# A change to a kernel

A Trainium2 kernel in raw Bass. Each change is traced through the code before it is run; then its result is given, and at the end why.

## The inputs

From the reference program:

~~~python
kernel_name = 'mk_adaln_d1_jaxref_r8_867e32'
_drawn_inputs = setup_inputs
def setup_inputs(seed: int=0):
    np.random.seed(seed)
    _w = jnp.asarray
    def _L0_attn_setup():
        import jax, jax.numpy as jnp
        import numpy as np
        import math
        D_MODEL = 128
        NUM_HEADS = 16
        D_K = D_MODEL // NUM_HEADS
        B, S = (2, 256)
        def _linear_weight(key, out_f, in_f):
            return jax.random.normal(key, (out_f, in_f), jnp.float32) * math.sqrt(2.0 / in_f)
        key = jax.random.key(seed)
        ks = jax.random.split(key, 5)
        x = jax.random.normal(ks[0], (B, S, D_MODEL), jnp.float32)
        return {'x': x, 'Wq': _linear_weight(ks[1], D_MODEL, D_MODEL), 'bq': jnp.zeros((D_MODEL,), jnp.float32), 'Wk': _linear_weight(ks[2], D_MODEL, D_MODEL), 'bk': jnp.zeros((D_MODEL,), jnp.float32), 'Wv': _linear_weight(ks[3], D_MODEL, D_MODEL), 'bv': jnp.zeros((D_MODEL,), jnp.float32), 'Wo': _linear_weight(ks[4], D_MODEL, D_MODEL), 'bo': jnp.zeros((D_MODEL,), jnp.float32)}
    _L0_attn_in = _L0_attn_setup()
    def _L0_ffn_setup():
        import jax, jax.numpy as jnp
        import numpy as np
        B, T, E = (2, 256, 128)
        NEXP, TOPK, INTER = (8, 2, 176)
        key = jax.random.key(seed)
        ks = jax.random.split(key, 5)
        s = 0.02
        return {'x': jax.random.normal(ks[0], (B, T, E), dtype=jnp.float32), 'gate_w': jax.random.normal(ks[1], (NEXP, E), dtype=jnp.float32) * s, 'wg': jax.random.normal(ks[2], (NEXP, INTER, E), dtype=jnp.float32) * s, 'wu': jax.random.normal(ks[3], (NEXP, INTER, E), dtype=jnp.float32) * s, 'wd': jax.random.normal(ks[4], (NEXP, E, INTER), dtype=jnp.float32) * s}
    _L0_ffn_in = _L0_ffn_setup()
    _L0_c = _w((lambda *s: np.random.randn(*s).astype(np.float32) * 0.05)(16, 128))
    _L0_wmod = _w((lambda *s: np.random.randn(*s).astype(np.float32) * 0.05)(128, 6 * 128) * 128 ** (-0.5))
    _d = {'L0_attn_x': _L0_attn_in['x'], 'L0_attn_Wq': _L0_attn_in['Wq'], 'L0_attn_bq': _L0_attn_in['bq'], 'L0_attn_Wk': _L0_attn_in['Wk'], 'L0_attn_bk': _L0_attn_in['bk'], 'L0_attn_Wv': _L0_attn_in['Wv'], 'L0_attn_bv': _L0_attn_in['bv'], 'L0_attn_Wo': _L0_attn_in['Wo'], 'L0_attn_bo': _L0_attn_in['bo'], 'L0_ffn_gate_w': _L0_ffn_in['gate_w'], 'L0_ffn_wg': _L0_ffn_in['wg'], 'L0_ffn_wu': _L0_ffn_in['wu'], 'L0_ffn_wd': _L0_ffn_in['wd'], 'L0_c': _L0_c, 'L0_wmod': _L0_wmod}
    _x0 = _d['L0_attn_x']
    _d['L0_attn_x'] = jax.random.normal(jax.random.fold_in(jax.random.key(seed), 1), (16, 512, 128), dtype=_x0.dtype)
    del _x0
    return _d
def setup_inputs(seed=0):
    import zlib
    import numpy as np
    out = dict(_drawn_inputs(seed))
    spreads = {'L0_attn_bq': (0.0, 0.687),
     'L0_attn_bk': (0.0, 0.8),
     'L0_attn_bv': (0.0, 0.1),
     'L0_attn_bo': (0.0, 0.327)}
    factors = {'L0_ffn_gate_w': 8.0, 'L0_ffn_wg': 8.0, 'L0_ffn_wu': 8.0, 'L0_ffn_wd': 8.0}
    for name, (base, spread) in spreads.items():
        noise = np.random.default_rng([zlib.crc32(name.encode()), seed]).standard_normal(out[name].shape)
        drawn = base * np.exp(spread * noise) if base else spread * noise
        out[name] = jnp.asarray(drawn.astype(out[name].dtype))
    for name, factor in factors.items():
        out[name] = (out[name] * factor).astype(out[name].dtype)
    return out
~~~

## The kernel

This version passes the check below. Parts that the changes do not touch are left out, as marked.

~~~python
import math
from contextlib import ExitStack
import concourse.bass as bass
import numpy as np
from concourse import mybir
F32 = mybir.dt.float32
BF16 = mybir.dt.bfloat16
I32 = mybir.dt.int32
U32 = mybir.dt.uint32
ALU = mybir.AluOpType
ACT = mybir.ActivationFunctionType
AX = mybir.AxisListType
P = 128
NB, S, D = 16, 512, 128
NH, DK = 16, 8
NE, INTER = 8, 176
QT = S // P
# ... lines 18 to 21 left out
EPS = 1e-5
SCALE = 1.0 / math.sqrt(DK)
PAIRS = NH // 2
# ... lines 25 to 27 left out
TERMS = 6
SIDE = 64
STACK = TERMS * DK
SHIFT = SIDE - 2
# ... lines 32 to 38 left out
STEPS = NH * QT // 2
# ... lines 40 to 48 left out
BLANKS = 2 * NSB * NE
# ... lines 50 to 57 left out
ROW_C, ROW_S, ROW_KEEP, ROW_AT, ROW_BASE, ROW_G = (sum((D, D, 1, 1, NE)[:i]) for i in range(6))
ROW_N = ROW_G + D
MAP_TILE, MAP_TRI, MAP_THR, MAP_FILL, MAP_N = (sum((TILES, NE * NE, FULL, NSB * NE)[:i]) for i in range(5))
MAP_STEPS = 14
ROOT_SEED = float(0x5F3759DF)
LATE = ([(NB, k) for k in range(GROUP, NH)] + [(NB + 1, 2), None, None, None, (NB + 1, 3), None]
        + [(NB + 1, k) for k in range(6, 12)] + [None, (NB + 2, 2)])
LATE_PAIRS = 2
COUNT_AT = (NB - 1, 0)
MAP_BURST = 3
LN_STEPS, ROUTE_STEPS, PLACE_STEPS = 12, 17, 10
def lin(f, n, d):
    if d is None:
        return f(n)
    assert f(n + 4) - f(n + 2) == f(n + 2) - f(n)
    return d * (f(n + 2) - f(n)) + f(n)
def wait(eng, sem, f, n, d):
    v = lin(f, n, d)
    if not isinstance(v, int) or v > 0:
        eng.wait_ge(sem, v)
def batch_of(n, d):
    return n if d is None else d * 2 + n
def along(eng, sem, f, q, d):
    v = f(q) if d is None else d * (f(q + 1) - f(q)) + f(q)
# ... lines 82 to 99 left out
def adaln_block(nc, x, Wq, bq, Wk, bk, Wv, bv, Wo, bo, gate_w, wg, wu, wd, c, wmod,
                ident_c, tri_c, rank_c, slots_c, map_c, place_c, out):
    with ExitStack() as ctx:
        def sb(name, shape, dt=F32):
            return ctx.enter_context(nc.sbuf_tensor(name, shape, dt))
        def sem(name):
            return ctx.enter_context(nc.semaphore(name))
        q_parts_d = nc.dram_tensor("q_parts_d", [NB, TERMS, P, S], BF16, kind="Internal").ap()
        k_parts_d = nc.dram_tensor("k_parts_d", [NB, TERMS, P, S], BF16, kind="Internal").ap()
# ... lines 109 to 119 left out
        place = sb("place", [P, 2 * QT + BLANKS])
# ... lines 121 to 151 left out
        q_st = [sb(f"q_st{i}", [P, PAIRS, S], BF16) for i in range(2)]
        k_st = [sb(f"k_st{i}", [P, PAIRS, S], BF16) for i in range(2)]
# ... lines 154 to 169 left out
        o_s = [sb(f"o_s{i}", [P, QT, GROUP, DK + 1]) for i in range(2)]
        o_rs = [sb(f"o_rs{i}", [P, QT, GROUP]) for i in range(2)]
        o_n = sb("o_n", [P, QT, NH, DK])
        o_t = sb("o_t", [P, S])
        z = sb("z", [P, S])
        x_r = sb("x_r", [P, QT, D])
        prm_t = sb("prm_t", [P, PRM])
        x1_s = sb("x1_s", [P, QT, D])
        st_b = sb("st_b", [P, QT, 6])
        mv_b = sb("mv_b", [P, QT, 2])
        ln2 = sb("ln2", [P, 4, QT])
        row = [sb(f"row{i}", [P, ROW_G]) for i in range(2)]
        h2 = [sb(f"h2_{i}", [P, 2, QT, XW]) for i in range(2)]
        h2_t = sb("h2_t", [P, S])
        route = sb("route", [P, 5, QT, NE])
        chosen = sb("chosen", [P, 2, QT, NE])
        top = sb("top", [P, 4, QT])
        odds = sb("odds", [P, 3, QT])
        either = sb("either", [P, QT, NE], BF16)
        before = sb("before", [P, NE], BF16)
# ... lines 190 to 216 left out
        def stack(st):
            return st[:, :, :].rearrange("p j s -> p (j s)").bitcast(F32)
        x_in = [stack((q_st[0], k_st[0])[i % 2])[:, XW * (i // 2):XW * (i // 2 + 1)] for i in range(SLOTS)]
        part = parts(map_area[:, :])
        tile_row = part(NPAIR * PADDED)[0:1].bitcast(I32).rearrange("p (q m) -> p q m", m=PADDED)
        tile_expert = part(NPAIR * PADDED)[0:1].bitcast(I32).rearrange("p (q m) -> p q m", m=PADDED)
        fill_row = part(NSB * NE)[0:1].bitcast(I32)
# ... lines 224 to 232 left out
        y_last = y_last + [stack((q_st[1], k_st[1])[i // 2])[:, 2 * S * (i % 2):2 * S * (i % 2 + 1)] for i in range(SBB - len(y_last))]
# ... lines 234 to 239 left out
        x_all_loaded = [sem(f"x_all_loaded{i}") for i in range(4)]
        ffn_loaded = sem("ffn_loaded")
        c_ready = sem("c_ready")
        setup_filled = sem("setup_filled")
        setup_drained = sem("setup_drained")
        fills_done = sem("fills_done")
        stacks_cleared = sem("stacks_cleared")
        ones_ready = sem("ones_ready")
        one_ready = sem("one_ready")
        ones_stacked = sem("ones_stacked")
        dve_step = sem("dve_step")
        prm_ready = sem("prm_ready")
        prm_stored = sem("prm_stored")
        xa_loaded = sem("xa_loaded")
        xn_ready = sem("xn_ready")
        misc_filled = sem("misc_filled")
        misc_drained = sem("misc_drained")
        pool_step = sem("pool_step")
        split_ready = sem("split_ready")
        parts_stored = [sem(f"{kind}_parts_stored") for kind in "qk"]
        stack_ready = sem("stack_ready")
# ... lines 261 to 265 left out
        st_ready = sem("st_ready")
        exps_done = sem("exps_done")
        pv_ready = sem("pv_ready")
        pv_taken = sem("pv_taken")
        o_rs_ready = sem("o_rs_ready")
        o_ready = sem("o_ready")
        xr_loaded = sem("xr_loaded")
        x1_stats = sem("x1_stats")
        stats_ready = sem("stats_ready")
        x1_stored = sem("x1_stored")
        row_stored = sem("row_stored")
        row_loaded = [sem(f"row_loaded{i}") for i in range(2)]
        blank_stored = sem("blank_stored")
        ln_step = sem("ln_step")
        ln2_step = sem("ln2_step")
        h2_ready = sem("h2_ready")
        route_step = sem("route_step")
        odds_ready = sem("odds_ready")
        scattered = sem("scattered")
        place_step = sem("place_step")
        rows_ready = sem("rows_ready")
        counts_summed = sem("counts_summed")
        counts_taken = sem("counts_taken")
        map_step = sem("map_step")
# ... lines 290 to 319 left out
        def gated(eng, y, gate):
            y, n = y.rearrange("p (t d) -> p t d", d=D), y.shape[1] // D
            return eng.tensor_tensor(y, y, gate.unsqueeze(1).to_broadcast([P, n, D]), ALU.mult)
        LAST_BY_POOL = (1, 4)
        def last_sum(eng, i):
            y = y_last[i][:, 0:S]
            eng.wait_ge(last_loaded[i], 48)
            eng.tensor_tensor(y, y, y_last[i][:, S:2 * S], ALU.add).then_inc(last_step[i], 1)
# ... lines 328 to 331 left out
            eng.tensor_tensor(y, y, x1_last[i], ALU.add).then_inc(last_step[i], 1)
        @block.sync
        def _(sp):
# ... lines 335 to 356 left out
            load_const(place[:, :], place_c, more_loaded)
# ... lines 358 to 365 left out
            for i in range(2):
                for side in range(2):
                    r0 = SIDE * side + SHIFT
                    sp.dma_start(k_st[i][r0:r0 + 2, :, :], ones_rows.unsqueeze(1).to_broadcast([2, PAIRS, S])
                                 ).then_inc(ones_stacked, 16)
            def store_prm(batches):
                sp.dma_start(prm_d.rearrange("b p k -> p b k")[:, batches], prm[:, batches, :]).then_inc(prm_stored, 16)
            def load_x_a(n, d):
# ... lines 374 to 379 stand in the diff
                b = batch_of(n, d)
                sp.dma_start(x_r[:, :, :], x[b].rearrange("(t p) d -> p t d", p=P)).then_inc(xr_loaded, 16)
                sp.dma_start(prm_t[:, :], prm_d[b]).then_inc(xr_loaded, 16)
            def stack_shift(b, g, d):
                wait(sp, shift_ready, lambda b: NG * b + g + 1, b, d)
                for part, rows in enumerate((shift_h, shift_l)):
                    sp.dma_start(q_st[b % 2][SHIFT + part:SIDE + SHIFT + part + 1:SIDE, 2 * g:2 * g + 2, :],
                                 rows[g % 2][:, :]).then_inc(shift_stacked, 16)
            def store_parts(i, n, d):
                b = batch_of(n, d)
                parts, dram = ((q_parts, q_parts_d), (k_parts, k_parts_d))[i]
                wait(sp, split_ready, lambda n: 2 * n + i + 1, n, d)
# ... lines 392 to 408 stand in the diff
                sp.dma_start(x1_d[b].rearrange("(t p) d -> p t d", p=P), x1_s[:, :, :]).then_inc(x1_stored, 16)
            def load_row(n, d):
                wait(sp, place_step, lambda n: PLACE_STEPS * (n - 1), n, d)
                b = batch_of(n, d)
                sp.dma_start(row[n % 2][:, :], row_d[bass.ds(b, 1), 0:ROW_G].to_broadcast([P, ROW_G])
                             ).then_inc(row_loaded[n % 2], 16)
            def values(table, high):
                return nc.values_load_multi_w_load_instructions(
                    table, engines=[mybir.EngineType.SP], min_val=0, max_val=high,
                    skip_runtime_bounds_check_because="a place within its expert's region, or behind its last row")[1]
            def fill(i):
                sp.wait_ge(map_step, MAP_STEPS * i + 2)
                for e in range(0, NE, 4):
                    n = NE * i + e
# ... lines 423 to 435 stand in the diff
                    load_x_r(b - 1, d)
                if 0 <= b < NB:
                    stack_shift(b, 2, d)
                if 0 <= b < NB:
                    stack_shift(b, 3, d)
                if 0 <= b - 1 < NB:
# ... lines 442 to 447 left out
                if b + 2 < NB:
                    store_parts(0, b + 2, d)
            sp.wait_ge(prm_ready, 2)
            store_prm(slice(0, EARLY))
            store_parts(0, 0, None)
# ... lines 453 to 477 left out
            def results(n, d, v):
                return ys_d[bass.ds(n * S + v * NB * S if d is None else d * (2 * S) + (n * S + v * NB * S), S), :
# ... lines 480 to 482 left out
            def load_sums(j, q, d):
                along(sp, out_stored[j], lambda q: 16 * (q - LAG), q, d)
                n = 2 * (q - LAG) + j
                b = n if d is None else d * 2 + n
# ... lines 487 to 489 left out
                sp.dma_start(gate_l[j], row_d[bass.ds(b, 1), ROW_G:ROW_N].to_broadcast([P, D])).then_inc(sums_loaded[j], 16)
            def store_out(j, q, d):
                along(sp, sum_step[j], lambda q: 6 * (q - LAG + 1), q, d)
                n = 2 * (q - LAG) + j
                b = n if d is None else d * 2 + n
                sp.dma_start(out[b].rearrange("(t p) d -> p t d", p=P), by_tile(y_sum[j][:, 0:S])).then_inc(out_stored[j], 16)
            def pair(q, d=None):
                for m in range(PAIR):
# ... lines 498 to 505 left out
                    if q >= LAG and m in LOAD_AT:
                        load_sums(LOAD_AT.index(m), q, d)
                    if q >= LAG and m >= PAIR - 2:
                        store_out(m - (PAIR - 2), q, d)
            def rows_of(q, m, d):
                place_q = slice(q, q + 1) if d is None else bass.ds(d + q, 1)
                return values(tile_row[:, place_q, m:m + 4].rearrange("p q m -> p (q m)"), X_ROWS - P)
            LOAD_AT = [SLOTS - AHEAD, SLOTS - AHEAD + 1]
            STORE_X1_AT = divmod(LATE.index((NB, 10)) + 2, PAIR)
# ... lines 515 to 534 left out
            sp.dma_start(gate_last.rearrange("p (b d) -> p b d", d=D),
                         row_d[NB - SBB:NB, ROW_G:ROW_N].unsqueeze(0).to_broadcast([P, SBB, D])).then_inc(gates_loaded, 16)
# ... lines 537 to 554 left out
        def _(pe):
# ... lines 556 to 586 left out
            def misc_step(kind, n, g, d):
# ... lines 588 to 618 left out
                elif kind == "h2T":
                    wait(pe, h2_ready, lambda n: n + 1, n, d)
# ... lines 621 to 629 left out
                elif kind == "where":
                    wait(pe, route_step, lambda n: ROUTE_STEPS * n + 12, n, d)
                    wait(pe, place_step, lambda n: PLACE_STEPS * n, n, d)
                    pe.matmul(misc[:, 0:QT * NE], trib[:, :], either[:, :, :].rearrange("p t e -> p (t e)"), start=True, stop=False)
                    for t in range(QT - 1):
                        pe.matmul(misc[:, NE * (t + 1):QT * NE], onesb[:, :],
                                  either[:, t:t + 1, :].to_broadcast([P, QT - 1 - t, NE]), start=False, stop=False)
                    mm = pe.matmul(misc[:, 0:QT * NE], onesb[:, :], before[:, :].unsqueeze(1).to_broadcast([P, QT, NE]),
# ... lines 638 to 647 left out
            def slot(b, k, d=None):
# ... lines 649 to 652 left out
                    for half in range(2):
                        t, step = 2 * (hh % 2) + half, 2 * k + half
                        if looks:
                            if k == 8 and half == 0:
                                wait(pe, stack_ready, lambda b: 16 * STACK_DMAS * (b + 2), b, d)
                            wait(pe, maxes_done, lambda b: STEPS * b + step + AHEAD_STEPS - 1, b, d)
                            for side in range(2):
                                rows = slice(SIDE * side, SIDE * side + SHIFT)
                                mm = pe.matmul(ps[:, 2 * half + side, :], q_st[bs % 2][rows, js, P * t:P * (t + 1)],
                                               k_st[bs % 2][rows, js, :], start=True, stop=True)
                            mm.then_inc(scores_ready, 1)
                        if exps:
                            if hh == 0 and half == 0:
                                wait(pe, shift_stacked, lambda b: 32 * (NG * b + g + 1), b, d)
                            wait(pe, exps_done, lambda b: STEPS * b + step, b, d)
                            for side in range(2):
                                rows = slice(SIDE * side, SIDE * side + SHIFT + 2)
                                mm = pe.matmul(ps[:, 2 * EXP_AREA + side, :], k_st[b % 2][rows, j, P * t:P * (t + 1)],
                                               q_st[b % 2][rows, j, :], start=True, stop=True)
                            mm.then_inc(st_ready, 1)
# ... lines 673 to 713 left out
            pe.wait_ge(exps_done, STEPS * NB)
# ... lines 715 to 741 left out
            def pair(q, d=None):
                experts = {}
                def read_experts(m, back=0):
                    place_q = slice(q - back, q - back + 1) if d is None else bass.ds(d + (q - back), 1)
                    experts.update(zip(range(m - back * PAIR, min(m + 4, PAIR) - back * PAIR), nc.values_load_multi_w_load_instructions(
                        tile_expert[:, place_q, m:m + 4].rearrange("p q m -> p (q m)"),
                        engines=[mybir.EngineType.PE], min_val=0, max_val=NE - 1,
                        skip_runtime_bounds_check_because="a count of at most NE experts, limited to NE - 1")[1]))
# ... lines 750 to 782 left out
        def _(act):
            act.wait_ge(consts_loaded, 16 * N_CONSTS)
            act.activation(c_silu[:, :], c_nat[:, :], ACT.Silu).then_inc(c_ready, 1)
            act.copy(b_perm[:, :].rearrange("p (h e j) -> p j h e", h=2, e=DK),
                     b_nat[0:2, :].rearrange("p (j h e) -> p j h e", h=2, e=DK)).then_inc(c_ready, 1)
            act.wait_ge(setup_filled, SETUP_W + 1)
            bank = ps[:, SETUP_W % 2, :]
            for i in range(2):
                act.copy(w_t[:, i, :].rearrange("p (h e j) -> p j h e", h=2, e=DK),
                         bank[:, P * i:P * (i + 1)].rearrange("p (j h e) -> p j h e", h=2, e=DK))
# ... lines 793 to 822 left out
            def misc_drain(kind, n, d):
# ... lines 824 to 830 left out
                elif kind == "v":
                    wait(act, pv_ready, lambda n: NG * (n - 1), n, d)
                    ins = act.copy(v_aug[n % 2][:, :, :, 0:DK], misc.rearrange("p (t h e) -> p t h e", t=QT, e=DK))
# ... lines 834 to 841 left out
            def group_drain(kind, n, g, d):
# ... lines 843 to 846 left out
                else:
                    wait(act, o_ready, lambda n: NG * n + g - 1, n, d)
                    ins = act.copy(o_s[g % 2][:, :, :, :],
                                   misc.rearrange("p (t i e) -> p t i e", t=QT, i=GROUP)[:, :, :, 0:DK + 1])
                ins.then_inc(misc_drained, 1)
            def slot(b, k, d=None):
                    g, hh = divmod(k, GROUP)
                    s = NG * b + g
                    for half in range(2):
                        t, step = 2 * (hh % 2) + half, 2 * k + half
                        if 0 <= s < NS:
                            pair_at = 2 * (hh // 2)
                            wait(act, st_ready, lambda b: STEPS * b + step + 1, b, d)
# ... lines 860 to 871 left out
                    if k == 10 and 0 <= b - 2 < NB:
                        wait(act, route_step, lambda b: ROUTE_STEPS * (b - 2) + 14, b, d)
                        wait(act, place_step, lambda b: PLACE_STEPS * (b - 2), b, d)
# ... lines 875 to 921 left out
        def _(dve):
# ... lines 923 to 927 left out
            def inverse_root(step, v, y, t):
                step(dve.tensor_scalar(y.bitcast(I32), v.bitcast(I32), -0.5, ROOT_SEED, ALU.mult, ALU.add))
                for _ in range(3):
                    step(dve.scalar_tensor_tensor(t, y, -0.5, y, ALU.mult, ALU.mult))
                    step(dve.tensor_tensor(t, t, v, ALU.mult))
                    step(dve.scalar_tensor_tensor(y, t, 1.5, y, ALU.add, ALU.mult))
            settled(dve.memset(before[:, :], 0.0))
            def moments(quarters):
# ... lines 936 to 945 left out
                settled(dve.tensor_scalar(rs4[:, 0, tiles], mv[:, tiles, 1], EPS, None, ALU.add))
                inverse_root(settled, rs4[:, 0, tiles], rs4[:, 1, tiles], rs4[:, 2, tiles])
                rstd = rs4[:, 1, tiles].rearrange("p (b t) -> p b t", t=QT)
                settled(dve.tensor_copy(prm[:, batches, RSTD:RSTD + QT], rstd))
                return dve.scalar_tensor_tensor(prm[:, batches, NMR:NMR + QT],
                                                mv[:, tiles, 0].rearrange("p (b t) -> p b t", t=QT), -1.0, rstd, ALU.mult, ALU.mult)
            def away_from_zero(gate, scratch, to):
                sign, size, neg = scratch
                settled(dve.tensor_scalar(sign, gate, 0.0, 2.0, ALU.is_ge, ALU.mult))
                settled(dve.tensor_scalar(sign, sign, -1.0, None, ALU.add))
                settled(dve.tensor_scalar(neg, gate, -1.0, None, ALU.mult))
                settled(dve.tensor_tensor(size, neg, gate, ALU.max))
                settled(dve.tensor_scalar(size, size, 0.25, None, ALU.max))
                return dve.tensor_tensor(to, sign, size, ALU.mult)
# ... lines 960 to 962 left out
            dve.tensor_scalar(prm[:, :, CA], mod[:, 1, :], 1.0, None, ALU.add).then_inc(prm_ready, 1)
            settled(away_from_zero(mod[:, 2, :], (gtmp[:, i, :] for i in range(3)), prm[:, :, GA]))
            dve.tensor_scalar(prm[:, :, GABO], prm[:, :, GA], bias[:, 3:4], None, ALU.mult).then_inc(prm_ready, 1)
# ... lines 966 to 968 left out
            settled(dve.tensor_scalar(row_s[:, ROW_C:ROW_C + D], mod_r[:, 1, :], 1.0, None, ALU.add))
            away_from_zero(mod_r[:, 2, :], (gtmp_r[:, i, :] for i in range(3)), row_s[:, ROW_G:ROW_N]).then_inc(prm_ready, 1)
            dve.wait_ge(more_loaded, 16 * N_MORE)
            def invert_sums(n, g, d):
                wait(dve, misc_drained, lambda n: at["o", NG * n + g] + 1, n, d)
                wait(dve, o_ready, lambda n: NG * n + g - 1, n, d)
                dve.reciprocal(o_rs[g % 2][:, :, :], o_s[g % 2][:, :, :, DK]).then_inc(o_rs_ready, 1)
            def take_x1(n, d):
# ... lines 977 to 979 left out
                wait(dve, h2_ready, lambda n: n, n, d)
                dve.tensor_tensor(x1_s[:, :, :].rearrange("p t d -> p (t d)"), misc,
                                  x_r[:, :, :].rearrange("p t d -> p (t d)"), ALU.add).then_inc(misc_drained, 1)
            def wide(v):
                return v.unsqueeze(2).to_broadcast([P, QT, NE])
            def router_step(i, n, d):
# ... lines 986 to 988 left out
                if 2 <= i <= 14:
                    wait(dve, route_step, lambda n: ROUTE_STEPS * n + i - 1, n, d)
                if i == 0:
                    wait(dve, misc_filled, lambda n: at["score", n] + 1, n, d)
                    wait(dve, route_step, lambda n: ROUTE_STEPS * n, n, d)
                    dve.tensor_copy(scores.rearrange("p t e -> p (t e)"), misc[:, 0:QT * NE]).then_inc(misc_drained, 1)
                elif i == 18:
                    wait(dve, misc_filled, lambda n: at["where", n] + 1, n, d)
                    wait(dve, row_loaded[n % 2], lambda n: 16 * (n // 2 + 1), n, d)
                    dve.tensor_tensor(place_all, misc[:, 0:QT * NE].rearrange("p (t e) -> p t e", e=NE),
                                      row[n % 2][:, ROW_BASE:ROW_G].unsqueeze(1).to_broadcast([P, QT, NE]), ALU.add
                                      ).then_inc(misc_drained, 1)
                else:
# ... lines 1002 to 1007 left out
                    elif i in (3, 9):
                        ins = dve.tensor_tensor(tmp, eq, rank[:, :, :], ALU.mult)
                    elif i in (4, 10):
                        ins = dve.tensor_reduce(first_rank, tmp, AX.X, ALU.max)
                    elif i in (5, 11):
                        if i == 5:
                            wait(dve, place_step, lambda n: PLACE_STEPS * n, n, d)
                        ins = dve.tensor_tensor(one_hot if i == 5 else two_hot, tmp, wide(first_rank), ALU.is_equal)
                    elif i == 6:
                        ins = dve.scalar_tensor_tensor(left, one_hot, -3.0e38, scores, ALU.mult, ALU.add)
                    elif i == 12:
                        ins = dve.tensor_tensor(either[:, :, :], one_hot, two_hot, ALU.add)
                    elif i == 13:
                        ins = dve.tensor_reduce(chosen_n[:, :], either[:, :, :].rearrange("p t e -> p e t"), AX.X, ALU.add)
                    elif i == 14:
                        ins = dve.tensor_tensor(margin, second, best, ALU.subtract)
                    elif i == 15:
                        ins = dve.tensor_copy(chosen_all[:, batch_of(n, d) if d is None else bass.ds(batch_of(n, d), 1), :],
                                              chosen_n[:, :])
                    elif i == 16:
                        wait(dve, odds_ready, lambda n: n + 1, n, d)
                        ins = dve.tensor_scalar(odds[:, 1, :], odds[:, 0, :], 1.0, None, ALU.add)
                    elif i == 17:
                        wait(dve, route_step, lambda n: ROUTE_STEPS * n + 16, n, d)
                        ins = dve.reciprocal(odds[:, 2, :], odds[:, 1, :])
                    ins.then_inc(route_step, 1)
            def norm_step(i, n, d):
                v, y, nmr, t = (ln2[:, j, :] for j in range(4))
                if i == 0:
                    wait(dve, stats_ready, lambda n: n + 1, n, d)
                    wait(dve, h2_ready, lambda n: n, n, d)
                    ins = dve.tensor_scalar(v, mv_b[:, :, 1], EPS, None, ALU.add)
                else:
                    wait(dve, ln_step, lambda n: LN_STEPS * n + i, n, d)
                    if i == 1:
                        ins = dve.tensor_scalar(y.bitcast(I32), v.bitcast(I32), -0.5, ROOT_SEED, ALU.mult, ALU.add)
                    elif i == LN_STEPS - 1:
                        ins = dve.scalar_tensor_tensor(nmr, mv_b[:, :, 0], -1.0, y, ALU.mult, ALU.mult)
                    elif i % 3 == 2:
                        ins = dve.scalar_tensor_tensor(t, y, -0.5, y, ALU.mult, ALU.mult)
                    elif i % 3 == 0:
                        ins = dve.tensor_tensor(t, t, v, ALU.mult)
                    else:
                        ins = dve.scalar_tensor_tensor(y, t, 1.5, y, ALU.add, ALU.mult)
                ins.then_inc(ln_step, 1)
            BATCH_TILES = NH * QT
            STATS_AT = 11
            AGGR_AT = QT * (STATS_AT + 1)
            NORM_AT = [AGGR_AT + 2 + i for i in range(LN_STEPS)]
            ROUTER_AT = ([BATCH_TILES + 27 + i for i in range(16)] + [BATCH_TILES + 46, BATCH_TILES + 47]
                         + [2 * BATCH_TILES + 11])
            def later_steps(b, spot, d):
                for lag in (1, 2, 3):
                    n, place = b - lag, BATCH_TILES * (lag - 1) + spot
                    if 0 <= n < NB:
                        if place in NORM_AT:
                            norm_step(NORM_AT.index(place), n, d)
                        if place in ROUTER_AT:
                            router_step(ROUTER_AT.index(place), n, d)
            def slot(b, k, d=None):
                    g, hh = divmod(k, GROUP)
                    s = NG * b + g
                    looks = 0 <= s + 2 < NS
                    for t in range(QT):
                        spot = QT * k + t
                        if 0 <= b - 1 < NB:
                            if k == STATS_AT and t == 0:
                                wait(dve, misc_drained, lambda b: at["x1", b - 1] + 1, b, d)
                                wait(dve, stats_ready, lambda b: b - 1, b, d)
                            if spot == AGGR_AT:
                                wait(dve, x1_stats, lambda b: 4 * b, b, d)
                                wait(dve, ln_step, lambda b: LN_STEPS * (b - 1), b, d)
                        if looks and t % 2 == 0:
                            step, tile = 2 * k + t // 2, 2 * (hh % 2) + t // 2
                            area = step % 2
                            if hh == 0 and t == 0 and s >= 0:
                                wait(dve, misc_filled, lambda b: at["shift", NG * b + g] + 1, b, d)
                            wait(dve, scores_ready, lambda b: STEPS * b + step + AHEAD_STEPS + 1, b, d)
                            dve.tensor_reduce(maxes[g % 2][:, :, hh // 2, tile:tile + 1], ps[:, 2 * area:2 * area + 2, :],
                                              AX.X, ALU.max).then_inc(maxes_done, 1)
                        other = (misc_at(b, k, 0) if t == 2 else misc_at(b, k - 1, 1) if t == 0 and k else None)
                        if other and other[0] == "x1":
# ... lines 1090 to 1092 left out
                        if 0 <= b - 1 < NB:
                            if k == STATS_AT:
                                dve.bn_stats(st_b[:, t, :], x1_s[:, t, :]).then_inc(x1_stats, 1)
                            if spot == AGGR_AT:
                                for i in range(QT):
                                    ins = dve.bn_aggr(mv_b[:, i, :], st_b[:, i, :])
                                ins.then_inc(stats_ready, 1)
# ... lines 1100 to 1103 left out
            def make_map(s, i):
                if i == 0:
                    dve.wait_ge(route_step, ROUTE_STEPS * SBB * (s + 1))
                    ins = dve.tensor_reduce(counts, chosen_all[:, SBB * s:SBB * (s + 1), :].rearrange("p b e -> p e b"), AX.X, ALU.add)
                else:
                    dve.wait_ge(map_step, MAP_STEPS * s + i)
                if i == 1:
# ... lines 1111 to 1118 left out
                    ins = dve.tensor_tensor(fill_row[:, NE * s:NE * (s + 1)], count,
                                            maps[:, MAP_FILL + NE * s:MAP_FILL + NE * (s + 1)], ALU.add)
                elif i == 2:
                    ins = dve.tensor_tensor(needs, count.unsqueeze(2).to_broadcast([1, NE, FULL]),
                                            maps[:, MAP_THR:MAP_FILL].unsqueeze(1).to_broadcast([1, NE, FULL]), ALU.is_gt)
                elif i == 3:
                    ins = dve.tensor_reduce(need, needs, AX.X, ALU.add)
                elif i == 4:
                    ins = dve.tensor_tensor(uptos, need.unsqueeze(1).to_broadcast([1, NE, NE]),
                                            maps[:, MAP_TRI:MAP_THR].rearrange("p (e f) -> p e f", f=NE), ALU.mult)
                elif i == 5:
                    ins = dve.tensor_reduce(upto, uptos, AX.X, ALU.add)
                elif i == 6:
                    ins = dve.tensor_tensor(done, upto.unsqueeze(1).to_broadcast([1, TILES, NE]),
                                            maps[:, MAP_TILE:MAP_TRI].unsqueeze(2).to_broadcast([1, TILES, NE]), ALU.is_le)
                elif i == 7:
                    ins = dve.tensor_reduce(owner, done, AX.X, ALU.add)
                elif i == 8:
                    ins = dve.tensor_tensor(done, done, need.unsqueeze(1).to_broadcast([1, TILES, NE]), ALU.mult)
                elif i == 9:
                    ins = dve.tensor_reduce(start, done, AX.X, ALU.add)
                elif i == 10:
                    ins = dve.tensor_tensor(start, maps[:, MAP_TILE:MAP_TRI], start, ALU.subtract)
                elif i == 11:
                    ins = dve.scalar_tensor_tensor(start, owner, float(REGION), start, ALU.mult, ALU.add)
                elif i in (12, 13):
                    table, v, ops = ((tile_row, start, (float(s * REGIONS * REGION), float(P), ALU.add, ALU.mult)),
# ... lines 1146 to 1164 left out
            def sum_part(j, i, q, d):
# ... lines 1166 to 1172 left out
                if op == 0:
                    ins = dve.tensor_tensor(y, y, y_sum[j][:, S + half * S // 2:S + (half + 1) * S // 2], ALU.add)
                elif op == 1:
                    ins = gated(dve, y, gate_l[j])
                else:
                    ins = dve.tensor_tensor(y, y, x1_l[j][:, own], ALU.add)
                ins.then_inc(sum_step[j], 1)
            SUM_AT = [PAIR - 8, PAIR - 7]
            def pair(q, d=None):
                for m in range(PAIR):
# ... lines 1183 to 1187 left out
                    if i < NTILE:
                        along(dve, silu_done, lambda q: PAIR * q + m + 1, q, d)
                        along(dve, hidt_ready, lambda q: PAIR * q + m - 1, q, d)
                        dve.tensor_tensor(hid[m % 2], silu[m % 2], ps[:, GU_BANK + m % 2, INTER:2 * INTER], ALU.mult
# ... lines 1192 to 1212 left out
            pair(NPAIR)
            for i in range(SBB):
                if i not in LAST_BY_POOL:
                    last_sum(dve, i)
        @block.gpsimd
        def _(pool):
            pool.memset(ones_rows, 1.0).then_inc(ones_ready, 1)
            pool.memset(one[:, :], 1.0).then_inc(one_ready, 1)
            pool.memset(blank[:, :], 0.0).then_inc(one_ready, 1)
            pool.wait_ge(one_ready, 2)
            for i in range(2):
                pool.memset(v_aug[i][:, :, :, DK + 1:VW], 0.0).then_inc(fills_done, 1)
                pool.memset(v_aug[i][:, :, :, DK:DK + 1], 1.0).then_inc(fills_done, 1)
            for st in q_st + k_st:
                pool.memset(stack(st), 0.0).then_inc(stacks_cleared, 1)
            pool.wait_ge(consts_loaded, 16 * N_CONSTS)
            pool.memset(ones[:, :], 1.0).then_inc(fills_done, 1)
            pool.memset(onesb[:, :], 1.0).then_inc(fills_done, 1)
            pool.wait_ge(more_loaded, 16 * N_MORE)
            pool.tensor_copy(trib[:, :], tri[:, :]).then_inc(fills_done, 1)
            pool.tensor_copy(blank[:, XW - 1:].bitcast(U32), place[:, 2 * QT:]).then_inc(one_ready, 1)
            pool.tensor_copy(place_u[:, :], place[:, 0:2 * QT]).then_inc(one_ready, 1)
            def split(kind, n, d):
# ... lines 1236 to 1238 left out
                wait(pool, parts_stored[i], lambda n: 48 * n, n, d)
                pool.tensor_tensor(parts[:, high, :], full[:, :], one[:, :].to_broadcast([P, S]), ALU.mult).then_inc(pool_step, 1)
                wait(pool, pool_step, lambda n: 6 * n + 3 * i + 1, n, d)
                pool.tensor_tensor(parts[:, mid, :], full[:, :], parts[:, high, :], ALU.subtract).then_inc(pool_step, 1)
                wait(pool, split_ready, lambda n: 2 * n + i, n, d)
                pool.tensor_tensor(rest[:, :], full[:, :], parts[:, high, :], ALU.subtract).then_inc(pool_step, 1)
                wait(pool, pool_step, lambda n: 6 * n + 3 * i + 3, n, d)
                pool.tensor_tensor(parts[:, low, :], rest[:, :], parts[:, mid, :], ALU.subtract).then_inc(split_ready, 1)
            def second_norm(n, d):
                rstd, nmr = (ln2[:, v, :].unsqueeze(2).to_broadcast([P, QT, D]) for v in (1, 2))
                scale, shift_by = (row[n % 2][:, c0:c0 + D].unsqueeze(1).to_broadcast([P, QT, D]) for c0 in (ROW_C, ROW_S))
                to, again = (h2[n % 2][:, v, :, 0:D] for v in range(2))
                wait(pool, row_loaded[n % 2], lambda n: 16 * (n // 2 + 1), n, d)
                wait(pool, scattered, lambda n: 16 * 2 * QT * (n - 1), n, d)
                wait(pool, ln_step, lambda n: LN_STEPS * (n + 1), n, d)
                pool.tensor_tensor(to, x1_s[:, :, :], rstd, ALU.mult).then_inc(ln2_step, 1)
                wait(pool, ln2_step, lambda n: 3 * n + 1, n, d)
                pool.tensor_tensor(to, to, nmr, ALU.add).then_inc(ln2_step, 1)
                wait(pool, ln2_step, lambda n: 3 * n + 2, n, d)
                pool.tensor_tensor(to, to, scale, ALU.mult).then_inc(ln2_step, 1)
                wait(pool, ln2_step, lambda n: 3 * n + 3, n, d)
                pool.tensor_tensor(again, to, shift_by, ALU.add)
                pool.tensor_tensor(to, to, shift_by, ALU.add).then_inc(h2_ready, 1)
            def split_shift(n, g, d):
                wait(pool, misc_drained, lambda n: at["shift", NG * n + g] + 1, n, d)
                wait(pool, shift_stacked, lambda n: 32 * (NG * n + g - 1), n, d)
                pool.tensor_tensor(shift_h[g % 2][:, :], shift_n[g % 2][:, :], one[0:4 * QT, :].to_broadcast([4 * QT, P]),
                                   ALU.mult).then_inc(shift_high, 1)
                wait(pool, shift_high, lambda n: NG * n + g + 1, n, d)
                pool.tensor_tensor(shift_l[g % 2][:, :], shift_n[g % 2][:, :], shift_h[g % 2][:, :], ALU.subtract
                                   ).then_inc(shift_ready, 1)
            def divide_o(n, g, d):
                wait(pool, o_rs_ready, lambda n: NG * n + g + 1, n, d)
                pool.tensor_tensor(o_n[:, :, GROUP * g:GROUP * (g + 1), :], o_s[g % 2][:, :, :, 0:DK],
                                   o_rs[g % 2][:, :, :].unsqueeze(3).to_broadcast([P, QT, GROUP, DK]), ALU.mult
                                   ).then_inc(o_ready, 1)
            def place_rows(n, d):
                weight, result_at = h2[n % 2][:, :, :, D], h2[n % 2][:, :, :, D + 1].bitcast(U32)
                done = lambda i: wait(pool, place_step, lambda n: PLACE_STEPS * n + i, n, d)
                wait(pool, misc_drained, lambda n: at["where", n] + 1, n, d)
                pool.tensor_tensor(spread[:, :, :].rearrange("p (v t) e -> p v t e", t=QT), chosen[:, :, :, :],
                                   route[:, 4:5, :, :].to_broadcast([P, 2, QT, NE]), ALU.mult).then_inc(place_step, 1)
                done(1)
                pool.tensor_tensor(halves[:, :, :], spread[:, :, 0:NE // 2], spread[:, :, NE // 2:NE], ALU.add).then_inc(place_step, 1)
                done(2)
                pool.tensor_tensor(quarters[:, :, :], halves[:, :, 0:NE // 4], halves[:, :, NE // 4:NE // 2], ALU.add
# ... lines 1285 to 1287 left out
                pool.tensor_tensor(rows_f[:, :], quarters[:, :, 0], quarters[:, :, 1], ALU.add).then_inc(place_step, 1)
                pool.tensor_tensor(with_n[:, :], before[:, :], chosen_n[:, :], ALU.add).then_inc(place_step, 1)
                done(5)
                pool.tensor_tensor(before[:, :], with_n[:, :], row[n % 2][:, ROW_KEEP:ROW_KEEP + 1].to_broadcast([P, NE]), ALU.mult
                                   ).then_inc(place_step, 1)
                pool.tensor_tensor(weight[:, 0, :], odds[:, 2, :], one[:, :].to_broadcast([P, QT]), ALU.mult).then_inc(place_step, 1)
                pool.tensor_tensor(weight[:, 1, :], odds[:, 0, :], odds[:, 2, :], ALU.mult).then_inc(place_step, 1)
                done(4)
                pool.tensor_tensor(result_at, place_u[:, :].rearrange("p (v t) -> p v t", t=QT),
                                   row[n % 2][:, ROW_AT:ROW_AT + 1].bitcast(U32).unsqueeze(2).to_broadcast([P, 2, QT]), ALU.add
# ... lines 1298 to 1300 left out
                wait(pool, place_step, lambda n: PLACE_STEPS * (n + 1), n, d)
                pool.tensor_tensor(rows_met[:, :], one[:, :], one[:, :], ALU.mult).then_inc(rows_ready, 1)
# ... lines 1303 to 1346 left out
            def pair(q, d=None):
                for m in range(PAIR):
                    i = PAIR * q + m
                    if i == LATE.index((NB, 5)):
                        o_of(NB, -1, None)
                    if i == LATE.index((NB, 15)) + 1:
                        second_norm(NB - 1, None)
                    for n, first, burst in ((NB - 2, LATE.index((NB + 1, 2)) + 1, 1), (NB - 1, len(LATE), 2)):
# ... lines 1355 to 1358 left out
                    if d is None:
                        pool.wait_ge(y_taken, i + 1)
                    else:
                        along(pool, gone_step, lambda q: PAIR * (q - LATE_PAIRS) + m + 1, q, d)
                        along(pool, y_taken, lambda q: PAIR * q + m + 1, q, d)
                        pool.tensor_tensor(gone[:, :], one[:, :], one[:, :], ALU.mult).then_inc(gone_step, 1)
# ... lines 1365 to 1368 left out
            pool.tensor_tensor(gone[:, :], one[:, :], one[:, :], ALU.mult).then_inc(gone_step, 1)
# ... lines 1370 to 1376 left out
def shape_constants():
# ... lines 1378 to 1386 left out
    place = np.arange(P)[:, None] + np.concatenate([np.arange(QT) * P, NB * S + np.arange(QT) * P,
                                                    2 * NB * S + np.arange(BLANKS) * P])[None, :]
    return {"ident_c": np.eye(P, dtype=f32), "tri_c": np.triu(np.ones((P, P), f32), 1),
            "rank_c": np.ascontiguousarray(rank), "slots_c": slots, "map_c": maps.astype(f32)[None, :], "place_c": place.astype(f32)}
# ... lines 1391 to 1402 left out
~~~

## The check

Each version is built for the chip and then run in the instruction-level simulator with its race detector on. The run must end, and the outputs must be finite and agree with the reference within bounds. A version can fail by a data race, a semaphore race, a deadlock, NaN or inf, wrong values, a read of memory that it has not written, or a refusal by the build. The simulator fills memory that was never written with NaN and refuses most reads of bytes that still belong to an earlier tile.

## Change 1, to the kernel above

~~~diff
--- before.py
+++ after.py
@@ -374,6 +374,8 @@
                 wait(sp, misc_drained, lambda n: at["hT", n - 1] + 1 if n > 1 else 0, n, d)
                 b = batch_of(n, d)
                 sp.dma_start(x_a[:, :, :], x[b].rearrange("(t p) d -> p t d", p=P)).then_inc(xa_loaded, 16)
+                if n > 1:
+                    wait(sp, st_ready, lambda n: STEPS * (n - 2), n, d)
                 sp.dma_start(prm_a[:, :], prm_d[b]).then_inc(xa_loaded, 16)
             def load_x_r(n, d):
                 wait(sp, misc_drained, lambda n: at["x1", n - 1] + 1 if n else 0, n, d)
@@ -392,17 +394,20 @@
                 for first, n_parts, u in PART_RUNS[i]:
                     sp.dma_start(dram[b][u:u + n_parts].rearrange("u r s -> r u s"), parts[:, first:first + n_parts, :]
                                  ).then_inc(parts_stored[i], 16)
-            def load_stacks(n, d):
+            def load_stack(i, n, d):
                 b = batch_of(n, d)
-                if d is None and n <= 1:
-                    sp.wait_ge(ones_stacked, 64)
-                for i, st, dram in ((0, q_st, q_parts_d), (1, k_st, k_parts_d)):
-                    wait(sp, parts_stored[i], lambda n: 48 * (n + 1), n, d)
-                    for side in range(2):
-                        lo = SIDE * side
-                        sp.dma_start(st[n % 2][lo:lo + STACK, :, :].rearrange("p j s -> p (j s)"),
-                                     dram[b][:, lo:lo + SIDE, :].rearrange("u (e j) s -> u e (j s)", e=DK)
-                                     ).then_inc(stack_ready, 16)
+                st, dram = ((q_st, q_parts_d), (k_st, k_parts_d))[i]
+                if i == 0:
+                    if d is None and n <= 1:
+                        sp.wait_ge(ones_stacked, 64)
+                    if d is None and n == NB - 1:
+                        sp.wait_ge(st_ready, STEPS * (NB - 2))
+                wait(sp, parts_stored[i], lambda n: 48 * (n + 1), n, d)
+                for side in range(2):
+                    lo = SIDE * side
+                    sp.dma_start(st[n % 2][lo:lo + STACK, :, :].rearrange("p j s -> p (j s)"),
+                                 dram[b][:, lo:lo + SIDE, :].rearrange("u (e j) s -> u e (j s)", e=DK)
+                                 ).then_inc(stack_ready, 16)
             def store_x1(n, d):
                 wait(sp, misc_drained, lambda n: at["x1", n] + 1, n, d)
                 b = batch_of(n, d)
@@ -423,13 +428,15 @@
                     for j, r0 in enumerate(values(fill_row[:, n:n + 4], X_ROWS - P)):
                         sp.dma_start(xs_d[bass.ds(r0, P), :], blank[:, n + j:n + j + XW]).then_inc(filled, 16)
             def batch(b, d=None):
+                if b + 1 < NB:
+                    store_parts(1, b + 1, d)
                 if b + 2 < NB and b >= 0:
                     load_x_a(b + 2, d)
+                    load_stack(0, b + 1, d)
                 if 0 <= b < NB:
                     stack_shift(b, 1, d)
                 if b + 1 < NB:
-                    store_parts(1, b + 1, d)
-                    load_stacks(b + 1, d)
+                    load_stack(1, b + 1, d)
                 if b == -1:
                     load_x_a(1, d)
                 if 0 <= b - 1 < NB:
~~~

### Trace

1. Hunks in order.
 - `load_x_a`: for `n > 1`, a wait on `st_ready` for `STEPS * (n - 2)` is added between the `x_a` load and the `prm_a` load.
 - `load_stacks(n, d)` becomes `load_stack(i, n, d)`. One call loads either `q_st[n % 2]` (i = 0) or `k_st[n % 2]` (i = 1) with two DMAs, each adding 16 to `stack_ready`. The `ones_stacked` wait, and a new `st_ready` wait for `n == NB - 1`, apply only to i = 0.
 - `batch`: `store_parts(1, b + 1)` moves to the front. `load_stack(0, b + 1, d)` is placed under `if b + 2 < NB and b >= 0`. `load_stack(1, b + 1, d)` stays under `if b + 1 < NB`, after `stack_shift(b, 1, d)`.

2. Constants. NB = 16, NH = 16, QT = 4, so `STEPS = NH * QT // 2` = 32. The group index comes from `divmod(k, GROUP)`, and `t = 2 * (hh % 2) + half` with groups g = 0..3 gives GROUP = 4 and NG = 4. NS is the total number of groups, 64.

3. The wait added to `load_x_a`. For n = 2 the value is 0 and no wait is issued. For n = 3 it is 32, and for n = 15 it is 416. In a loop, `lin` needs equal differences; the function is linear with slope 32, so the assertion holds. The function is called from `batch(b)` with n = b + 2, so the wait asks for 32·b. PE adds one to `st_ready` per half slot, 32 per batch. Reaching 32·b means every exp-side matmul through batch b-1 has completed.

4. Does this protect the earlier q load? `load_stack(0, b + 1)` overwrites `q_st[(b + 1) % 2]`, last used by batch b-1. The last reads of that buffer are the `st_ready` matmuls with `q_st[b % 2]` as moving operand, and the score matmuls for a group run two groups ahead of them. The increment sits on the last exp-side matmul of the step, and matmuls complete in program order by the Trainium skill's TensorE page. `STEPS * b` therefore covers the old readers, so this reuse is ordered where the call stands behind that wait on SP.

5. Can that wait block on itself? For b = 1 it asks for 32, the end of batch 0. Batch 0's own shifts g = 1, 2, 3 were stacked in `batch(0)`, ahead of it on SP. Through those shifts the wait does not depend on a later SP instruction, so no cycle comes from them.

6. Moved `store_parts(1, b + 1)`. It waits `split_ready` for `2 * (b + 1) + 2`, and now stands before `stack_shift(b, 1)`. Whether the k projection of b + 1 can finish before the group 1 shift is stacked depends on the misc schedule, which is left out. This remains open; it matters only if the rest holds.

7. Which batches now get each stack load? By hand:
 - b = -1: `b + 1 < NB` holds, giving `load_stack(1, 0)`. The other guard needs `b >= 0`, so `load_stack(0, 0)` is not issued.
 - b = 0: both guards hold, giving `load_stack(0, 1)` and `load_stack(1, 1)`.
 - b = 7: both hold, loading q and k for batch 8.
 - b = 13: b + 2 = 15 < 16, loading q and k for batch 14.
 - b = 14: b + 2 = 16 is not below 16, so `load_stack(0, 15)` is not issued; `load_stack(1, 15)` is.
 - b = 15: neither holds.
 The q loads cover n = 1..14 and the k loads n = 0..15.

8. Could an unseen line issue the missing two? `load_stack` is a new name, and the hunks contain every changed line. The left-out code is unchanged and cannot call it. The branch `n == NB - 1` inside `load_stack` for i == 0 is consequently never reached.

9. Count `stack_ready`. The old code issued 4 DMAs per batch, 64 per batch and 1024 in all. The new code issues 16·32 from k and 14·32 from q, 512 + 448 = 960. PE waits at slot k == 8, half 0: `wait(pe, stack_ready, lambda b: 16 * STACK_DMAS * (b + 2), b, d)`. The definition of `STACK_DMAS` is not printed; four DMAs per batch in the passing code give 4. Its waits are then 64 at b = -1, 128 at b = 0, and 1024 at b = 14.

10. First trip. At b = -1, k = 8, `looks` starts because s + 2 = 0. PE needs 64. `batch(-1)` supplies only two k DMAs, total 32. Where can the other 32 come from? The next are the q loads of batch 1, in `batch(0)`. SP first has to pass `store_parts(0, 1)` at the end of `batch(-1)` and then `store_parts(1, 1)`, which waits for `split_ready` >= 4. Those splits need PE's q and k projections of batch 1. If any of these PE steps lies after slot (-1, 8), SP waits on PE and PE on SP, a closed cycle. The `misc_at` table is left out, but batch 1's input is itself loaded by `load_x_a(1, d)` after batch 0's stack load, and `batch` stores k one batch ahead, so those projections very likely lie there.

11. Suppose instead that PE passed there. It would compute batch 0's scores from `q_st[0]` holding only the memset zeros, and each later wait would be fed by one batch's surplus. The final wait at b = 14 asks for 1024 with at most 960 ever posted. Slot (14, 8) is reached with s + 2 = 60 < 64, so `looks` is true and the wait is issued. A hang is unavoidable on this path too.

12. The remaining change: `load_stack(1, 0)` no longer follows the `ones_stacked` wait. The ones go to rows 62, 63 and 126, 127, while the stack DMAs write rows 0..47 and 64..111. These bytes are disjoint. PE's later reading of the ones rows is past the blocked wait. The clearing wait before the ones DMAs lies in left-out lines of the same SP queue.

13. Weighing. The certain fault is the pair of missing q stack loads: the wait total falls 64 short on every schedule, and most likely PE already stops at b = -1 with 32 of 64. Wrong scores or an ambiguous semaphore fill would require PE to pass that first wait, which is less likely. The forecast is a deadlock.

Verdict before the run: it deadlocks (chance of passing: 3 in 100).

### Result

The version deadlocked.

~~~text
DeadlockException: Deadlock detected!
simulate(): machine quiescent with 48 timeline(s) still parked — deadlock:
  core 0 I-11228: parked on SemWait { wait: SyncWait { sync_type: semaphore, id: 127, ant_name: Some("scores_ready"), wait_mode: sem_ge_imm, wait_value: Some(1), wait_reg: None }, receive_overhead_ns: 7 }
  core 0 I-13708: parked on SemWait { wait: SyncWait { sync_type: semaphore, id: 121, ant_name: Some("misc_drained"), wait_mode: sem_ge_imm, wait_value: Some(7), wait_reg: None }, receive_overhead_ns: 35 }
[cut]
~~~

## Trying a fix

Steps 7, 9 and 10 found this. DVE's wait for `scores_ready` 1 is its first; PE holds only 32 of 64 on `stack_ready`. Repair must issue `load_stack(0, b + 1, d)` for b = -1 and 14 too: its `NB - 1` branch already carries the missing reuse wait.

~~~diff
--- before.py
+++ after.py
@@ -433,4 +433,5 @@
                 if b + 2 < NB and b >= 0:
                     load_x_a(b + 2, d)
+                if b + 1 < NB:
                     load_stack(0, b + 1, d)
                 if 0 <= b < NB:
~~~

Four stack loads per batch bring `stack_ready` to 64 at b = -1 and 1024 at b = 14. Reuse of `q_st` is ordered by `load_x_a` for b = 1 to 13, and by the wait for 448 at b = 14. The remaining risk is step 6: `store_parts(1, b + 1, d)` now precedes the group 1 shift, and likely its projection falls early enough in the left-out schedule. Chance of passing: 86 in 100.

The patched version passed the check.

The pass confirms that q loads for batches 0 and 15 were what was missing, and it bears out the order that step 6 left open; the patched version was not run on a chip. The patch cures the fault and gives up no part of the change. "PE holds only 32 of 64" is arithmetic that takes `STACK_DMAS` as 4, since the printed message does not show `stack_ready`. The added `st_ready` waits were not tested alone.

## Why change 1 failed

A wait for at least a count is met only if that many increments are posted before it without its own help. The Trainium skill on debugging hangs lists unsatisfiable semaphore waits as a cause. Before the change one call of `load_stacks(b + 1, d)` under `if b + 1 < NB:` issued the q and k loads together, so every batch got both. By the code's arithmetic the final wait for 1024 can never be met with 960 posted, so a chip would hang too.

The trace in hindsight. The forecast was right. Step 7 decided it, and step 10 placed the stop. Step 11 has one false phrase, "fed by one batch's surplus": by the end of `batch(0)` 32 + 64 = 96 are issued against 128, so the wait would need 32 from the following batch, whose q load stands behind the `st_ready` wait for 32; there is no surplus. Its path was not run. Its last count, 960 against 1024, holds.

Step 9 inferred `STACK_DMAS` as 4, and step 10 rested on the left-out misc schedule. The pass settles step 6: the moved `store_parts(1, b + 1, d)` stays. The patched version also keeps the `load_x_a` wait of steps 4 and 5, and it ran to the end with it; that it orders the reuse for b = 1 to 13 is argued from the code, as no run left it out.

To carry over. When a loader that served all its streams in one call is split and the calls go under different guards, list the batch numbers each guard admits, first and last included, and compare the summed increments with the first and the last wait.
